# A change to a kernel

A Trainium2 kernel in raw Bass. Each change is traced through the code before it is run; then its result is given, and at the end why.

## The reference

~~~python
import numpy as np
import jax
import jax.numpy as jnp
def _softmax(x, axis=-1):
    return jax.nn.softmax(x, axis=axis)
def _gelu(x):
    return jax.nn.gelu(x, approximate=True)
def _silu(x):
    return jax.nn.silu(x)
def _sigmoid(x):
    return jax.nn.sigmoid(x)
def _layernorm(x, axis=-1, eps=1e-05):
    m = jnp.mean(x, axis=axis, keepdims=True)
    v = jnp.var(x, axis=axis, keepdims=True)
    return (x - m) / jnp.sqrt(v + eps)
def _scatter_add(tgt, idx, src, axis=0):
    return tgt.at[idx].add(src)
def _segment_sum(src, seg, n):
    return jax.ops.segment_sum(src, seg, n)
kernel_name = 'mk_recurrent_d1_jaxref_r4_983f5b'
def setup_inputs(seed: int=0):
    np.random.seed(seed)
    _w = jnp.asarray
    def _L0_attn_setup():
        import jax, jax.numpy as jnp
        import numpy as np
        N_HEADS = 16
        WINDOW = 128
        EPS = 1e-06
        NEG_INF = -1e+30
        def _l2norm(t):
            n = jnp.sqrt(jnp.sum(t * t, axis=-1, keepdims=True))
            return t / jnp.maximum(n, EPS)
        key = jax.random.key(seed)
        ks = jax.random.split(key, 5)
        B, T, D = (2, 512, 256)
        scale = 1.0 / np.sqrt(D)
        return {'x': jax.random.normal(ks[0], (B, T, D), dtype=jnp.float32), 'Wq': jax.random.normal(ks[1], (D, D), dtype=jnp.float32) * scale, 'Wk': jax.random.normal(ks[2], (D, D), dtype=jnp.float32) * scale, 'Wv': jax.random.normal(ks[3], (D, D), dtype=jnp.float32) * scale, 'Wo': jax.random.normal(ks[4], (D, D), dtype=jnp.float32) * scale}
    _L0_attn_in = _L0_attn_setup()
    def _L0_ffn_setup():
        import jax, jax.numpy as jnp
        import numpy as np
        BLOCK = 16
        _GRID = jnp.array([0.0, 0.5, 1.0, 1.5, 2.0, 3.0, 4.0, 6.0], dtype=jnp.float32)
        _MID = jnp.array([0.25, 0.75, 1.25, 1.75, 2.5, 3.5, 5.0], dtype=jnp.float32)
        def fp4_quant_dequant(x):
            shape = x.shape
            xb = x.reshape(shape[:-1] + (shape[-1] // BLOCK, BLOCK))
            scale = jnp.max(jnp.abs(xb), axis=-1, keepdims=True) / 6.0
            scale = jnp.maximum(scale, jnp.float32(1e-12))
            xn = xb / scale
            idx = jnp.searchsorted(_MID, jnp.abs(xn))
            q = _GRID[idx] * jnp.sign(xn) * scale
            return q.reshape(shape)
        def fp4_linear(x, w):
            xq = fp4_quant_dequant(x)
            wq = fp4_quant_dequant(w)
            return jnp.einsum('bsk,nk->bsn', xq, wq)
        key = jax.random.key(seed)
        k1, k2, k3, k4 = jax.random.split(key, 4)
        H, I = (256, 704)
        x = jax.random.normal(k1, (4, 1024, H), dtype=jnp.float32)
        w_gate = jax.random.normal(k2, (I, H), dtype=jnp.float32) * 0.02
        w_up = jax.random.normal(k3, (I, H), dtype=jnp.float32) * 0.02
        w_down = jax.random.normal(k4, (H, I), dtype=jnp.float32) * 0.02
        return {'x': x, 'w_gate': w_gate, 'w_up': w_up, 'w_down': w_down}
    _L0_ffn_in = _L0_ffn_setup()
    _d = {'L0_attn_x': _L0_attn_in['x'], 'L0_attn_Wq': _L0_attn_in['Wq'], 'L0_attn_Wk': _L0_attn_in['Wk'], 'L0_attn_Wv': _L0_attn_in['Wv'], 'L0_attn_Wo': _L0_attn_in['Wo'], 'L0_ffn_w_gate': _L0_ffn_in['w_gate'], 'L0_ffn_w_up': _L0_ffn_in['w_up'], 'L0_ffn_w_down': _L0_ffn_in['w_down']}
    _x0 = _d['L0_attn_x']
    _d['L0_attn_x'] = jax.random.normal(jax.random.fold_in(jax.random.key(seed), 1), (2, 2048, 256), dtype=_x0.dtype)
    del _x0
    return _d
def reference(L0_attn_x, L0_attn_Wq, L0_attn_Wk, L0_attn_Wv, L0_attn_Wo, L0_ffn_w_gate, L0_ffn_w_up, L0_ffn_w_down):
    def _L0_attn_ref(x, Wq, Wk, Wv, Wo):
        import jax, jax.numpy as jnp
        import numpy as np
        N_HEADS = 16
        WINDOW = 128
        EPS = 1e-06
        NEG_INF = -1e+30
        def _l2norm(t):
            n = jnp.sqrt(jnp.sum(t * t, axis=-1, keepdims=True))
            return t / jnp.maximum(n, EPS)
        B, T, D = x.shape
        H, hd = (N_HEADS, D // N_HEADS)
        def proj(W):
            return jnp.einsum('btd,ed->bte', x, W).reshape(B, T, H, hd).transpose(0, 2, 1, 3)
        q = _l2norm(proj(Wq))
        k = _l2norm(proj(Wk))
        v = proj(Wv)
        attn = jnp.einsum('bhqd,bhkd->bhqk', q, k)
        pos = jnp.arange(T)
        rel = pos[None, :] - pos[:, None]
        mask = (rel < 0) | (rel >= WINDOW)
        base = jnp.linspace(0.0, 1.0, H, dtype=x.dtype)
        slopes = jnp.power(jnp.asarray(2.0, x.dtype), -(8.0 * base))
        alibi = -jnp.abs(rel).astype(x.dtype)[None, :, :] * slopes[:, None, None]
        bias = jnp.where(mask[None, :, :], jnp.asarray(NEG_INF, x.dtype), alibi)
        attn = jax.nn.softmax(attn + bias[None], axis=-1)
        out = jnp.einsum('bhqk,bhkd->bhqd', attn, v)
        out = out.transpose(0, 2, 1, 3).reshape(B, T, D)
        return jnp.einsum('btd,ed->bte', out, Wo)
    def _L0_ffn_ref(x, w_gate, w_up, w_down):
        import jax, jax.numpy as jnp
        import numpy as np
        BLOCK = 16
        _GRID = jnp.array([0.0, 0.5, 1.0, 1.5, 2.0, 3.0, 4.0, 6.0], dtype=jnp.float32)
        _MID = jnp.array([0.25, 0.75, 1.25, 1.75, 2.5, 3.5, 5.0], dtype=jnp.float32)
        def fp4_quant_dequant(x):
            shape = x.shape
            xb = x.reshape(shape[:-1] + (shape[-1] // BLOCK, BLOCK))
            scale = jnp.max(jnp.abs(xb), axis=-1, keepdims=True) / 6.0
            scale = jnp.maximum(scale, jnp.float32(1e-12))
            xn = xb / scale
            idx = jnp.searchsorted(_MID, jnp.abs(xn))
            q = _GRID[idx] * jnp.sign(xn) * scale
            return q.reshape(shape)
        def fp4_linear(x, w):
            xq = fp4_quant_dequant(x)
            wq = fp4_quant_dequant(w)
            return jnp.einsum('bsk,nk->bsn', xq, wq)
        gate = fp4_linear(x, w_gate)
        y = fp4_linear(x, w_up)
        h = jax.nn.silu(gate) * y
        return fp4_linear(h, w_down)
    x = L0_attn_x
    xn = _layernorm(x, axis=-1)
    s = _L0_attn_ref(xn, L0_attn_Wq, L0_attn_Wk, L0_attn_Wv, L0_attn_Wo)
    g = _silu(_L0_ffn_ref(xn, L0_ffn_w_gate, L0_ffn_w_up, L0_ffn_w_down))
    x = x + s * g
    return x
_drawn_inputs = setup_inputs
def setup_inputs(seed=0):
    import zlib
    import numpy as np
    out = dict(_drawn_inputs(seed))
    spreads = {}
    factors = {'L0_attn_Wq': 8.0,
     'L0_attn_Wk': 8.0,
     'L0_attn_Wv': 8.0,
     'L0_attn_Wo': 8.0,
     'L0_ffn_w_gate': 8.0,
     'L0_ffn_w_up': 8.0,
     'L0_ffn_w_down': 8.0}
    for name, (base, spread) in spreads.items():
        noise = np.random.default_rng([zlib.crc32(name.encode()), seed]).standard_normal(out[name].shape)
        drawn = base * np.exp(spread * noise) if base else spread * noise
        out[name] = jnp.asarray(drawn.astype(out[name].dtype))
    for name, factor in factors.items():
        out[name] = (out[name] * factor).astype(out[name].dtype)
    return out
~~~

## The kernel

This version passes the check below. Parts that the changes do not touch are left out, as marked.

~~~python
import math
from contextlib import ExitStack
import numpy as np
import concourse.bass as bass
from concourse import mybir
F32, F32R, F16, I32 = mybir.dt.float32, mybir.dt.float32r, mybir.dt.float16, mybir.dt.int32
ALU = mybir.AluOpType
ACT = mybir.ActivationFunctionType
AX = mybir.AxisListType.X
P = 128
BATCH, SEQ, D = 2, 2048, 256
HEADS, HD = 16, 16
FF = 704
QB = 16
TILES = BATCH * SEQ // P
TPB = SEQ // P
KT = D // P
FT = math.ceil(FF / P)
FP = FT * P
HALF = FF // 2
GU_ROWS = 2 * FF // P
LN_EPS, NORM_EPS, SCALE_MIN = 1e-5, 1e-6, 1e-12
STEP_BITS = 0x40800000
MAGIC_A, MAGIC_B = 1.5 * 2**21, 1.5 * 2**22
TIE = 1.0 + 2.0**-22
RSQRT_SEED = 1597463007.0
BIAS_CENTRE = 80
X_GROUP = 4
X_RING = 16
# ... lines 30 to 35 stand in the diff
    with ctx:
        def sb(name, shape, dt=F32):
            return ctx.enter_context(nc.sbuf_tensor(name, shape, dt))
        def sem(name):
            return ctx.enter_context(nc.semaphore(name))
        x_all = sb("x_all", [P, X_RING, D])
        ident = sb("ident", [P, P])
        ident16 = sb("ident16", [P, P], F16)
        wproj = [sb(f"wproj_{p}", [P, KT, 4 * D], F32R) for p in ("hi", "lo")]
# ... lines 45 to 51 stand in the diff
        qk_stack = sb("qk_stack", [P, 2 * HEADS, 4, HD], F16)
        qk_sq = sb("qk_sq", [P, 2 * HEADS, HD])
        qk_raw = sb("qk_raw", [P, 2 * HEADS, HD])
        qk_unit = sb("qk_unit", [P, 2 * HEADS, HD])
        stats = sb("stats", [P, 6])
        moments = [sb(f"moments{i}", [P, 2]) for i in range(3)]
        NS = 2 * HEADS + 1
        ss = sb("ss", [P, NS])
        rsq = [sb(f"rsq{i}", [P, NS]) for i in range(2)]
        newton = sb("newton", [P, NS])
        rstd = sb("rstd", [P, 3])
        xn = [sb(f"xn{i}", [P, D]) for i in range(2)]
        xq = [sb(f"xq{i}", [P, D]) for i in range(2)]
        class Scratch:
            def __init__(self, tag, width):
                self.amax = sb(f"{tag}_amax", [P, width // QB])
                self.scale = sb(f"{tag}_scale", [P, width // QB])
                self.wide = sb(f"{tag}_wide", [P, width // QB])
                self.rscale = sb(f"{tag}_rscale", [P, width // QB])
                self.norm = sb(f"{tag}_norm", [P, width])
                self.magic = sb(f"{tag}_magic", [P, width])
        sx, sh = Scratch("sx", D), Scratch("sh", FF)
        xnT = [[sb(f"xnT{p}{i}", [P, KT, P], F32R) for p in ("hi", "lo")] for i in range(2)]
        xqT = [[sb(f"xqT{p}{i}", [P, KT, P], F32R) for p in ("hi", "lo")] for i in range(2)]
        gate = [sb(f"gate{i}", [P, HALF]) for i in range(2)]
        h_raw = [sb(f"h_raw{i}", [P, FF]) for i in range(2)]
        h_q = [sb(f"h_q{i}", [P, FP]) for i in range(2)]
        hT = [sb(f"hT_{p}", [P, FT, P], F32R) for p in ("hi", "lo")]
        ffn_gate = [sb(f"ffn_gate{i}", [P, D]) for i in range(FG_BUFS)]
        pv_t = sb("pv_t", [P, HEADS // 4, P])
        den = sb("den", [P, HEADS])
# ... lines 83 to 89 stand in the diff
        esem = {e: sem(f"s_{e}") for e in ENG}
        s_load = {n: sem(f"s_load_{n}") for n in
                  ["wproj", "wg", "wu", "wd", "keyfac", "ident", *[f"x{i}" for i in range(X_LOADS)]]}
        s_store = [sem(f"s_store{i}") for i in range(Y_BUFS)]
        at = {("load", n): (s, 16) for n, s in s_load.items()}
        steps = {e: [] for e in [*ENG, "sync"]}
        fresh = {e: [] for e in ENG}
        def step(eng, fn, waits=(), name=None):
            fresh[eng].append((fn, [w for w in waits if w is not None], name))
        held = {e: {} for e in ENG}
        def settle(order={}):
            for eng, queued in fresh.items():
                groups, group = {}, []
                for s in queued:
                    group.append(s)
                    if s[2] is not None:
                        groups[s[2][0]] = groups.get(s[2][0], []) + group
                        if eng not in order:
                            steps[eng] += group
                        group = []
                assert not group
                if eng in order:
                    for label in order[eng].split():
                        if label[0] == "<":
                            steps[eng] += held[eng].pop(label[1:], [])
                            held[eng][label[1:]] = groups.pop(label[1:], [])
                        else:
                            steps[eng] += groups.pop(label, [])
                    assert not groups, (eng, list(groups))
                queued.clear()
        def emit(eng, engine):
            for fn, waits, name in steps[eng]:
# ... lines 122 to 126 left out
        def v(fn, waits=(), name=None): step("dve", fn, waits, name)
        def a(fn, waits=(), name=None): step("act", fn, waits, name)
        def g(fn, waits=(), name=None): step("pool", fn, waits, name)
        def pe(fn, waits=(), name=None): step("pe", fn, waits, name)
        bank_reader = [None] * BANKS
        turn = [0]
        def take(last_reader):
            b = turn[0] % BANKS
            turn[0] += 1
            free, bank_reader[b] = bank_reader[b], last_reader
            return bank[b], free
# ... lines 138 to 141 left out
        def quantise(tag, t, src, dst, s, src_ready, dst_free, mul):
            width = src.shape[1]
            n = width // QB
            amax, scale, wide, rscale = (z[:, 0:n] for z in (s.amax, s.scale, s.wide, s.rscale))
            norm, magic = s.norm[:, 0:width], s.magic[:, 0:width]
            k = lambda w: (f"{w}.{tag}", t)
            v(lambda e: e.tensor_reduce(amax, blocks(src), AX, ALU.max, apply_absolute_value=True),
              [src_ready, s.free], k("amax"))
            v(lambda e: e.tensor_scalar(scale, amax, 1.0 / 6.0, SCALE_MIN, ALU.mult, ALU.max),
              [k("amax")], k("scale"))
            v(lambda e: e.tensor_scalar(wide, scale, TIE, None, ALU.mult), [k("scale")], k("wide"))
            v(lambda e: e.reciprocal(rscale, wide), [k("wide")], k("rscale"))
            step(mul, lambda e: e.tensor_tensor(blocks(norm), blocks(src), per_block(rscale, n), ALU.mult),
                 [k("rscale")], k("norm"))
            v(lambda e: e.tensor_scalar(magic.bitcast(I32), norm.bitcast(I32), STEP_BITS, None,
                                        ALU.bitwise_and), [k("norm")], k("bits"))
            a(lambda e: e.activation(magic, magic, ACT.Copy, bias=MAGIC_B, scale=MAGIC_A),
              [k("bits")], k("magic"))
            step(mul, lambda e: e.tensor_tensor(norm, norm, magic, ALU.add), [k("magic")], k("up"))
            step(mul, lambda e: e.tensor_tensor(norm, norm, magic, ALU.subtract), [k("up")], k("grid"))
            step(mul, lambda e: e.tensor_tensor(blocks(dst), blocks(norm), per_block(scale, n), ALU.mult),
                 [k("grid"), dst_free], k("q"))
            s.free = k("q")
        sx.free = sh.free = None
        def transpose_split(tag, t, srcs, hi, lo, src_ready, dst_free):
            cols = P * len(srcs)
            b, free = take((f"lo.{tag}", t))
            for j, s in enumerate(srcs):
                pe(lambda e, j=j, s=s: e.transpose(b[:, j * P:(j + 1) * P], s, ident[:]),
                   [*src_ready, ("load", "ident"), free] if j == 0 else (),
                   (f"tr.{tag}", t) if j == len(srcs) - 1 else None)
            a(lambda e: e.activation(hi, b[:, 0:cols], ACT.Copy), [(f"tr.{tag}", t), dst_free], (f"hi.{tag}", t))
            v(lambda e: e.tensor_tensor(lo, b[:, 0:cols], hi.bitcast(F32), ALU.subtract),
              [(f"hi.{tag}", t)], (f"lo.{tag}", t))
        def product(out, lhs, rhs, lo, hi, kts, waits, name, free):
            terms = [(0, 0), (0, 1), (1, 0)]
            n = 0
            for kt in range(kts):
                for i, j in terms:
                    first, last = n == 0, n == kts * 3 - 1
                    pe(lambda e, i=i, j=j, kt=kt, first=first, last=last:
                       e.matmul(out, lhs[i][:, kt, :], rhs[j][:, kt, lo:hi], start=first, stop=last),
                       [*waits, free] if first else (), name if last else None)
# ... lines 185 to 235 stand in the diff
        flat = lambda z: z[:].rearrange("p k n -> p (k n)")
        per_head = lambda z, n: z.rearrange("p (h o) -> p h o", o=1).to_broadcast([P, n, HD])
        def ln_stats(t):
            m = moments[t % 3]
            v(lambda e: e.bn_stats(stats[:], x_all[:, t % X_RING, :]),
              [("load", f"x{t // X_GROUP}"), since(t - 1, "moments")], ("stats", t))
            v(lambda e: e.bn_aggr(m[:], stats[:]), [("stats", t)], ("moments", t))
            v(lambda e: e.tensor_scalar(ss[:, 2 * HEADS:NS], m[:, 1:2], LN_EPS, None, ALU.add),
              [("moments", t)], ("var", t))
        def keep_rstd(t, r, ready):
            v(lambda e: e.tensor_copy(rstd[:, t % 3:t % 3 + 1], r), [ready], ("rstd", t))
        def x_norm(t):
            m = moments[t % 3]
            v(lambda e: e.tensor_scalar(xn[t % 2][:], x_all[:, t % X_RING, :], m[:, 0:1],
                                        rstd[:, t % 3:t % 3 + 1], ALU.subtract, ALU.mult),
              [("rstd", t), since(t - 2, "tr.xn")], ("xn", t))
            quantise("x", t, xn[t % 2][:], xq[t % 2][:], sx, ("xn", t), since(t - 2, "tr.xq"), "dve")
        def x_transposes(t):
            transpose_split("xn", t, [xn[t % 2][:, k * P:(k + 1) * P] for k in range(KT)],
                            *map(flat, xnT[t % 2]), [("xn", t)], since(t - 2, "v_mm"))
            transpose_split("xq", t, [xq[t % 2][:, k * P:(k + 1) * P] for k in range(KT)],
                            *map(flat, xqT[t % 2]), [("q.x", t)], since(t - 2, "up_mm1"))
        def projections(t):
# ... lines 259 to 265 stand in the diff
            a(lambda e: e.activation(qk_raw[:], qk, ACT.Copy), [since(t - 1, "unit")], ("qk_raw", t))
            v(lambda e: e.tensor_reduce(ss[:, 0:2 * HEADS], qk_sq[:], AX, ALU.add), [("qk_sq", t)], ("ss_raw", t))
            v(lambda e: e.tensor_scalar(ss[:, 0:2 * HEADS], ss[:, 0:2 * HEADS], NORM_EPS**2, None, ALU.max),
              [("ss_raw", t)], ("ss", t))
            more = t + 2 < TILES
            if more:
                ln_stats(t + 2)
            n = NS if more else 2 * HEADS
            r, done = rsqrt("rs", t, ss[:, 0:n], n, [("ss", t), since(t + 2, "var")])
            if more:
                keep_rstd(t + 2, r[:, 2 * HEADS:NS], done)
            unit = qk_unit[:]
            v(lambda e: e.tensor_tensor(unit, qk_raw[:], per_head(r[:, 0:2 * HEADS], 2 * HEADS), ALU.mult),
              [done, ("qk_raw", t), since(t - 1, "hi_k2")], ("unit", t))
            q_, k_ = slice(0, HEADS), slice(HEADS, 2 * HEADS)
            hi = qk_stack[:, :, 0, :]
            a(lambda e: e.activation(hi, unit, ACT.Copy), [("unit", t), since(t - 1, "kT_mm")], ("hi_qk", t))
            v(lambda e: e.tensor_tensor(qk_stack[:, q_, 2, :], unit[:, q_], hi[:, q_], ALU.subtract),
              [("hi_qk", t)], ("lo_q", t))
            v(lambda e: e.tensor_tensor(qk_stack[:, k_, 1, :], unit[:, k_], hi[:, k_], ALU.subtract),
              [("hi_qk", t)], ("lo_k", t))
# ... lines 287 to 296 stand in the diff
                    ("kT", HEADS, k_slots[:, t % K_SLOTS], [("lo_k", t), ("hi_k2", t)], since(t - K_SLOTS, "scores3"))):
                b, free = take((nm, t))
                b16 = b[:].bitcast(F16).rearrange("p (h n) -> p h n", n=P)
                for pr in range(HEADS // 2):
                    src = qk_stack[:, h0 + 2 * pr:h0 + 2 * pr + 2, :, :].rearrange("p h s d -> p (h s d)")
# ... lines 302 to 308 stand in the diff
            return (0 if own < prev else 1), slice(lo, hi + 1, hi - lo)
        def scores(j, grp):
            own, pair = halves(j)
            first = j % TPB == 0
            older = (f"exp{grp - 1}", j) if grp else since(j - 1, "exp3")
            for n in range(GRP):
                e_, b_ = divmod(n, 2)
                head = grp * GRP + n
                r = slice(64 * b_, 64 * b_ + 3 * HD)
# ... lines 318 to 322 left out
                pe(lambda e, out=out, keys=keys, qs=qs: e.matmul(out, keys, qs, start=True, stop=True),
                   [("qT", j), ("kT", j), older] if n == 0 else (), (f"scores{grp}", j) if n == GRP - 1 else None)
            side = slice(own, own + 1) if first else slice(0, 2)
            src = sc[:, :, :, side, :].rearrange("p b e h q -> p (b e) h q")
            dst = probs[j % P_BUFS][:, grp, :, side, :]
            a(lambda e: e.activation(dst, src, ACT.Exp),
              [(f"scores{grp}", j), since(j - P_BUFS, "pv") or ("lo.wd4", 0)], (f"exp{grp}", j))
            own_p = probs[j % P_BUFS][:, grp, :, own, :]
            prev_p = probs[j % P_BUFS][:, grp, :, 1 - own, :]
            g(lambda e: e.affine_select(out=own_p, in_=own_p, compare_op=ALU.is_ge, fill=0.0, base=0,
                                        pattern=[[0, GRP], [-1, P]], channel_multiplier=1),
              [(f"exp{grp}", j)], (f"mask_own{grp}", j))
            if not first:
                g(lambda e: e.affine_select(out=prev_p, in_=prev_p, compare_op=ALU.is_gt, fill=0.0, base=0,
                                            pattern=[[0, GRP], [1, P]], channel_multiplier=-1),
                  [(f"exp{grp}", j)], (f"mask_prev{grp}", j))
        def attend(i):
            last = i % TPB == TPB - 1
            b, free = take(("pv_t", i))
            own = halves(i)[0]
            waits = [("v_own", i), ("mask_own3", i), free]
            if not last:
                nxt = 1 - halves(i + 1)[0]
                waits += [("v_next", i + 1), ("mask_prev3", i + 1)]
            for grp in range(4):
                for part in range(1 if last else 2):
                    for n in range(GRP):
# ... lines 350 to 354 left out
                        pe(lambda e, n=n, grp=grp, pr=pr, va=va, part=part: e.matmul(
                            b[32 * n:32 * n + 32, grp * P:(grp + 1) * P], va, pr,
                            start=part == 0, stop=part == 1 or last),
                           waits, ("pv", i) if done else None)
# ... lines 359 to 361 left out
        def normalise(i):
            b, free = take(("att", i))
# ... lines 364 to 374 left out
        def output(i):
            bo, free = take(("gated", i))
# ... lines 377 to 380 left out
            g(lambda e: e.tensor_tensor(yb[:], yb[:], x_all[:, i % X_RING, :], ALU.add), [("gated", i)], ("y", i))
# ... lines 382 to 384 left out
            nxt = i // X_GROUP + X_RING // X_GROUP
            if i % X_GROUP == X_GROUP - 1 and nxt < X_LOADS:
                load(f"x{nxt}", *xg(nxt), [("y", i)])
        def gate_up(t, half):
            lo, hi = half * HALF, (half + 1) * HALF
            bg, free = take((f"silu{half}", t))
            product(bg[:, 0:HALF], xqT[t % 2], wgu, lo, hi, KT, [("lo.xq", t), ("lo.wgu18", 0)],
                    (f"gate_mm{half}", t), free)
            bu, free = take((f"h{half}", t))
            product(bu[:, 0:HALF], xqT[t % 2], wgu, FF + lo, FF + hi, KT, (), (f"up_mm{half}", t), free)
            a(lambda e: e.activation(gate[half][:], bg[:, 0:HALF], ACT.Silu),
              [(f"gate_mm{half}", t), since(t - 1, f"h{half}")], (f"silu{half}", t))
            v(lambda e: e.tensor_tensor(h_raw[t % 2][:, lo:hi], bu[:, 0:HALF], gate[half][:], ALU.mult),
              [(f"silu{half}", t), (f"up_mm{half}", t), since(t - 2, "norm.h")], (f"h{half}", t))
        def h_quantise(t):
            quantise("h", t, h_raw[t % 2][:], h_q[t % 2][:, 0:FF], sh, ("h1", t), since(t - 2, "tr.h1"), "pool")
        def h_transposes(t):
            for part, (k0, k1) in enumerate(((0, 4), (4, FT))):
                transpose_split(f"h{part}", t, [h_q[t % 2][:, k * P:(k + 1) * P] for k in range(k0, k1)],
                                *[z[:, k0:k1, :].rearrange("p k n -> p (k n)") for z in hT],
                                [("q.h", t), ("pad_h", t % 2)], since(t - 1, "down_mm"))
        def down(t):
            b, free = take(("down", t))
            product(b[:, 0:D], hT, wdn, 0, D, FT, [("lo.h1", t), ("lo.wd4", 0)], ("down_mm", t), free)
            fg = ffn_gate[t % FG_BUFS][:]
            a(lambda e: e.activation(fg, b[:, 0:D], ACT.Copy), [("down_mm", t), since(t - FG_BUFS, "gated")], ("down", t))
        def down_silu(t):
            fg = ffn_gate[t % FG_BUFS][:]
            a(lambda e: e.activation(fg, fg, ACT.Silu), [("down", t)], ("ffn_gate", t))
        for t in (0, 1):
            ln_stats(t)
# ... lines 416 to 479 stand in the diff
            if 0 <= t - 4:
                output(t - 4)
            if 0 <= t - 1 < TILES:
                scores(t - 1, 0)
            if t < TILES:
                gate_up(t, 0)
            if 0 <= t - 1 < TILES:
                h_transposes(t - 1)
# ... lines 488 to 494 left out
            if t + 1 < TILES:
                x_transposes(t + 1)
            if t + 2 < TILES:
                x_norm(t + 2)
            if 0 <= t - 1 < TILES:
                down(t - 1)
                scores(t - 1, 2)
            if 0 <= t - 2 < TILES:
                down_silu(t - 2)
            if 0 <= t - 3 < TILES:
                normalise(t - 3)
            if t < TILES:
                stack_transposes(t)
            if 0 <= t - 1 < TILES:
                scores(t - 1, 3)
# ... lines 510 to 515 stand in the diff
        for eng in ENG:
            n = 0
            for _, _, name in steps[eng]:
                if name is not None:
                    n += 1
                    at[name] = (esem[eng], n)
        with nc.Block() as block:
            @block.tensor
            def _(e): emit("pe", e)
            @block.vector
            def _(e): emit("dve", e)
            @block.scalar
            def _(e): emit("act", e)
            @block.gpsimd
            def _(e): emit("pool", e)
            @block.sync
            def _(e):
                emit("sync", e)
                for i in range(Y_BUFS):
                    e.wait_ge(s_store[i], 16 * len(range(i, TILES, Y_BUFS)))
def kernel(L0_attn_x, L0_attn_Wq, L0_attn_Wk, L0_attn_Wv, L0_attn_Wo, L0_ffn_w_gate, L0_ffn_w_up, L0_ffn_w_down):
# ... lines 537 to 543 stand in the diff
            [np.asarray(w).T for w in (L0_attn_Wq, L0_attn_Wk, L0_attn_Wv, L0_attn_Wo)], axis=1)),
        "wg": np.ascontiguousarray(L0_ffn_w_gate),
        "wu": np.ascontiguousarray(L0_ffn_w_up),
        "wd": np.ascontiguousarray(L0_ffn_w_down),
        "key_factors": np.exp(-slopes * offset).astype(np.float32),
        "identity": np.eye(P, dtype=np.float32),
    }
    nc = bacc.Bacc("TRN2", target_bir_lowering=False, num_devices=1)
    aps = [nc.dram_tensor(n, v.shape, mybir.dt.from_np(v.dtype), kind="ExternalInput").ap() for n, v in arrays.items()]
    out = nc.dram_tensor("out", (BATCH * SEQ, D), F32, kind="ExternalOutput").ap()
    build(nc, *aps, out)
    r = run_bass_kernel_spmd(nc, [arrays], core_ids=[0])
    return r.results[0]["out"].reshape(BATCH, SEQ, D)
~~~

## The check

Each version is built for the chip and then run in the instruction-level simulator with its race detector on. The run must end, and the outputs must be finite and agree with the reference within bounds. A version can fail by a data race, a semaphore race, a deadlock, NaN or inf, wrong values, a read of memory that it has not written, or a refusal by the build. The simulator fills memory that was never written with NaN and refuses most reads of bytes that still belong to an earlier tile. The race detector takes semaphore waits and drains, with what follows from them, as order. Queue order serves between TensorE's matmuls and transposes, except in the row-tile case below; on another engine it does not order a compute instruction's write after an earlier compute instruction's read, whatever the distance. It also counts as data races, when nothing orders them, two engines on one PSUM bank and 32-partition quadrant, reads included; two matmuls from different row tiles of one tiling mode into one bank and quadrant; and two Pool instructions in which different Q7 cores both read or both write the same 16 partitions, the cores being counted from each operand's start partition. A wait on an engine's compute instruction covers its earlier compute instructions. Most reads of SBUF or PSUM bytes last written under another tensor's name are refused, padding included.

## Change 1, to the kernel above

~~~diff
--- before.py
+++ after.py
@@ -30,6 +30,7 @@
 P_BUFS, Q_SLOTS, K_SLOTS, V_SLOTS, Y_BUFS, FG_BUFS = 3, 4, 2, 4, 3, 4
 X_LOADS = TILES // X_GROUP
 GRP = 4
+GU_LOTS = [(0, 3, "dve"), (3, 5, "pool"), (5, 7, "dve"), (7, 9, "pool"), (9, GU_ROWS, "dve")]
 BANKS = 6
 def build(nc, x_d, wproj_d, wg_d, wu_d, wd_d, keyfac_d, ident_d, out_d):
     ctx = ExitStack()
@@ -45,7 +46,8 @@
         wgu = [sb(f"wgu_{p}", [P, KT, 2 * FF], F32R) for p in ("hi", "lo")]
         wdn = [sb(f"wdn_{p}", [P, FT, D], F32R) for p in ("hi", "lo")]
         keyfac = sb("keyfac", [P, 2, HEADS])
-        probs = [sb(f"probs{i}", [P, HEADS // GRP, GRP, 2, P]) for i in range(P_BUFS)]
+        probs_all = sb("probs", [P, P_BUFS, HEADS // GRP, GRP, 2, P])
+        probs = [probs_all[:, i] for i in range(P_BUFS)]
         q_slots = sb("q_slots", [P, Q_SLOTS, HEADS // 2, P], F16)
         k_slots = sb("k_slots", [P, K_SLOTS, HEADS // 2, P], F16)
         vals = sb("vals", [P, V_SLOTS, 2, HEADS, 32])
@@ -83,7 +85,7 @@
         att = sb("att", [P, D])
         attT = [sb(f"attT_{p}", [P, KT, P], F32R) for p in ("hi", "lo")]
         y = [sb(f"y{i}", [P, D]) for i in range(Y_BUFS)]
-        stage = [b[:].rearrange("p a b c d -> p (a b c d)") for b in probs]
+        stage = probs_all[:].rearrange("p i a b c d -> p (i a b c d)")
         sc = ctx.enter_context(nc.psum_tensor("scores", [P, 2, 2, 2, P], F32))
         bank = [ctx.enter_context(nc.psum_tensor(f"bank{i}", [P, 512], F32)) for i in range(BANKS)]
         ENG = {"pe": nc.tensor, "dve": nc.vector, "act": nc.scalar, "pool": nc.gpsimd}
@@ -185,51 +187,55 @@
                     n += 1
         def rsqrt(tag, t, src, n, ready):
             k = lambda w: (f"{w}.{tag}", t)
-            r0, r1, tmp = rsq[0][:, 0:n], rsq[1][:, 0:n], newton[:, 0:n]
-            v(lambda e: e.tensor_scalar(r0.bitcast(I32), src.bitcast(I32), -0.5, RSQRT_SEED,
+            y0, z, tmp = rsq[0][:, 0:n], rsq[1][:, 0:n], newton[:, 0:n]
+            c = 3.0 / 8.0
+            v(lambda e: e.tensor_scalar(y0.bitcast(I32), src.bitcast(I32), -0.5, RSQRT_SEED,
                                         ALU.mult, ALU.add), ready, k("seed"))
-            cur, other, prev = r0, r1, k("seed")
-            for i in range(3):
-                v(lambda e, c=cur: e.tensor_tensor(tmp, c, c, ALU.mult), [prev], k(f"sq{i}"))
-                v(lambda e: e.scalar_tensor_tensor(tmp, tmp, -0.5, src, ALU.mult, ALU.mult),
-                  [k(f"sq{i}")], k(f"hx{i}"))
-                v(lambda e, c=cur, o=other: e.scalar_tensor_tensor(o, tmp, 1.5, c, ALU.add, ALU.mult),
-                  [k(f"hx{i}")], k(f"it{i}"))
-                cur, other, prev = other, cur, k(f"it{i}")
-            return cur, prev
+            v(lambda e: e.tensor_tensor(tmp, y0, y0, ALU.mult), [k("seed")], k("rs1"))
+            v(lambda e: e.tensor_tensor(tmp, tmp, src, ALU.mult), [k("rs1")], k("rs2"))
+            v(lambda e: e.scalar_tensor_tensor(tmp, tmp, -10.0 / 3.0, tmp, ALU.add, ALU.mult), [k("rs2")], k("rs3"))
+            v(lambda e: e.scalar_tensor_tensor(z, tmp, 5.0, y0, ALU.add, ALU.mult), [k("rs3")], k("rs4"))
+            v(lambda e: e.tensor_tensor(tmp, z, z, ALU.mult), [k("rs4")], k("rs5"))
+            v(lambda e: e.scalar_tensor_tensor(tmp, tmp, -0.5 * c**3, src, ALU.mult, ALU.mult), [k("rs5")], k("rs6"))
+            v(lambda e: e.scalar_tensor_tensor(y0, tmp, 1.5 * c, z, ALU.add, ALU.mult), [k("rs6")], k("root"))
+            return y0, k("root")
         def sync(fn, waits=()):
             steps["sync"].append((fn, list(waits), None))
         def load(name, dst, src, waits=()):
             sync(lambda e: e.dma_start(dst, src).then_inc(s_load[name], 16), waits)
-        stage_raw = stage[0][:, 0:GU_ROWS * D]
-        stage_dn = stage[2][:, 0:2 * FF]
-        stage_proj = stage[2][:, 2 * FF:2 * FF + KT * 4 * D]
+        n_gu, n_dn, n_pr = GU_ROWS * D, 2 * FF, KT * 4 * D
+        cuts = np.cumsum([0, n_gu, n_gu, n_dn, n_dn, n_pr, 4 * n_gu // QB, 4 * n_dn // QB])
+        gu_raw, gu_magic, dn_raw, dn_magic, pr_raw, gu_small, dn_small = (
+            stage[:, c0:c1] for c0, c1 in zip(cuts, cuts[1:]))
         xg = lambda i: (x_all[:, i * X_GROUP % X_RING:i * X_GROUP % X_RING + X_GROUP, :],
                         x_d[i * X_GROUP * P:(i + 1) * X_GROUP * P, :].rearrange("(t p) d -> p t d", p=P))
         load("x0", *xg(0))
-        load("ident", ident[:], ident_d)
+        load("wproj", pr_raw.rearrange("p (k n) -> p k n", k=KT), wproj_d.rearrange("(k p) n -> p k n", p=P))
         half_rows = FF // P
         rest = FF - half_rows * P
-        raw_t = stage_raw.rearrange("p (r d) -> p r d", d=D)
+        raw_t = gu_raw.rearrange("p (r d) -> p r d", d=D)
         load("wg", raw_t[:, 0:half_rows, :], wg_d[0:half_rows * P, :].rearrange("(r p) d -> p r d", p=P))
         load("wg", raw_t[0:rest, half_rows, :], wg_d[half_rows * P:FF, :])
         load("wu", raw_t[rest:P, half_rows, :], wu_d[0:P - rest, :])
         load("wu", raw_t[:, half_rows + 1:GU_ROWS, :], wu_d[P - rest:FF, :].rearrange("(r p) d -> p r d", p=P))
         at[("load", "wg")] = (s_load["wg"], 32)
         at[("load", "wu")] = (s_load["wu"], 32)
-        load("wproj", stage_proj.rearrange("p (k n) -> p k n", k=KT), wproj_d.rearrange("(k p) n -> p k n", p=P))
-        load("wd", stage_dn.rearrange("p (r f) -> p r f", f=FF), wd_d.rearrange("(r p) f -> p r f", p=P))
-        load("keyfac", keyfac[:], keyfac_d)
+        load("wd", dn_raw.rearrange("p (r f) -> p r f", f=FF), wd_d.rearrange("(r p) f -> p r f", p=P))
         for i in range(1, X_RING // X_GROUP):
             load(f"x{i}", *xg(i))
+        for n, dst, src in (("ident", ident, ident_d), ("keyfac", keyfac, keyfac_d)):
+            steps["act"].append((lambda e, n=n, dst=dst, src=src: e.dma_start(dst[:], src).then_inc(s_load[n], 16),
+                                 [], None))
         g(lambda e: e.memset(qk_stack[:, :, 3, :], 0.0), (), ("pad_stack", 0))
         g(lambda e: e.memset(vals[:, :, :, :, HD:32], 0.0), (), ("pad_vals", 0))
         for i in range(2):
             g(lambda e, i=i: e.memset(h_q[i][:, FF:FP], 0.0), (), ("pad_h", i))
             g(lambda e, i=i: e.memset(wdn[i][:, FT - 1, :].bitcast(F32), 0.0), (), ("pad_wdn", i))
-        v(lambda e: e.tensor_copy(ident16[:], ident[:]), [("load", "ident")], ("ident16", 0))
+        a(lambda e: e.activation(ident16[:], ident[:], ACT.Copy), [("load", "ident")], ("ident16", 0))
         for s in range(V_SLOTS):
-            v(lambda e, s=s: e.tensor_copy(vals[:, s, :, :, HD], keyfac[:]),
+            g(lambda e, s=s: e.tensor_copy(vals[:, s, 0, :, HD], keyfac[:, 0]),
+              [("pad_vals", 0), ("load", "keyfac")], ("ones", s))
+            g(lambda e, s=s: e.tensor_tensor(vals[:, s, 1, :, HD], keyfac[:, 0], keyfac[:, 1], ALU.mult),
               [("pad_vals", 0), ("load", "keyfac")], ("ones", s))
         def since(t, name):
             return (name, t) if 0 <= t < TILES else None
@@ -259,7 +265,7 @@
             xT = xnT[t % 2]
             b, free = take(("qk_raw", t))
             product(b[:], xT, wproj, 0, 2 * D, KT, [("lo.xn", t), ("lo.wproj", KT - 1)], ("qk_mm", t), free)
-            bv, free = take(("v_next", t))
+            bv, free = take(("v_own", t))
             product(bv[:, 0:D], xT, wproj, 2 * D, 3 * D, KT, (), ("v_mm", t), free)
             qk = b[:].rearrange("p (h d) -> p h d", d=HD)
             a(lambda e: e.activation(qk_sq[:], qk, ACT.Square), [("qk_mm", t), since(t - 1, "ss_raw")], ("qk_sq", t))
@@ -287,10 +293,11 @@
             a(lambda e: e.activation(qk_stack[:, q_, 1, :], unit[:, q_], ACT.Copy), (), ("hi_q2", t))
             a(lambda e: e.activation(qk_stack[:, k_, 2, :], unit[:, k_], ACT.Copy), (), ("hi_k2", t))
             val = bv[:, 0:D].rearrange("p (h d) -> p h d", d=HD)
-            for j, nm in enumerate(("v_own", "v_next")):
-                v(lambda e, j=j: e.tensor_tensor(vals[:, t % V_SLOTS, j, :, 0:HD], val,
-                                                 per_head(keyfac[:, j, :], HEADS), ALU.mult),
-                  [("v_mm", t), ("ones", t % V_SLOTS), since(t - V_SLOTS, "pv")], (nm, t))
+            mine, nxt = (vals[:, t % V_SLOTS, j, :, 0:HD] for j in range(2))
+            v(lambda e: e.tensor_tensor(mine, val, per_head(keyfac[:, 0], HEADS), ALU.mult),
+              [("v_mm", t), ("ones", t % V_SLOTS), since(t - V_SLOTS, "pv")], ("v_own", t))
+            g(lambda e: e.tensor_tensor(nxt, mine, per_head(keyfac[:, 1], HEADS), ALU.mult),
+              [("v_own", t)], ("v_next", t))
         def stack_transposes(t):
             for nm, h0, dst, waits, old in (
                     ("qT", 0, q_slots[:, t % Q_SLOTS], [("lo_q", t), ("hi_q2", t)], since(t - Q_SLOTS + 1, "scores3")),
@@ -302,7 +309,10 @@
                     pe(lambda e, pr=pr, src=src, b16=b16: e.transpose(b16[:, pr, :], src, ident16[:]),
                        [*waits, ("pad_stack", 0), ("ident16", 0), free] if pr == 0 else (),
                        (nm + "_mm", t) if pr == HEADS // 2 - 1 else None)
-                v(lambda e, dst=dst, b16=b16: e.tensor_copy(dst, b16), [(nm + "_mm", t), old], (nm, t))
+                if nm == "qT":
+                    v(lambda e, dst=dst, b16=b16: e.tensor_copy(dst, b16), [(nm + "_mm", t), old], (nm, t))
+                else:
+                    a(lambda e, dst=dst, b16=b16: e.activation(dst, b16, ACT.Copy), [(nm + "_mm", t), old], (nm, t))
         def halves(j):
             own, prev = j % Q_SLOTS, (j - 1) % Q_SLOTS
             lo, hi = min(own, prev), max(own, prev)
@@ -416,64 +426,70 @@
             r, done = rsqrt("ln", t, ss[:, 2 * HEADS:NS], 1, [("var", t)])
             keep_rstd(t, r, done)
         x_norm(0)
+        for kt in range(KT):
+            raw = pr_raw.rearrange("p (k n) -> p k n", k=KT)[:, kt, :]
+            a(lambda e, kt=kt, raw=raw: e.activation(wproj[0][:, kt, :], raw, ACT.Copy), [("load", "wproj")], ("hi.wproj", kt))
+            v(lambda e, kt=kt, raw=raw: e.tensor_tensor(wproj[1][:, kt, :], raw, wproj[0][:, kt, :].bitcast(F32),
+                                                       ALU.subtract), [("hi.wproj", kt)], ("lo.wproj", kt))
+        x_norm(1)
         class Staging:
             free = None
-        wst = Staging()
-        n_gu, n_dn = GU_ROWS * D, 2 * FF
-        small = stage[1][:, n_gu:n_gu + 4 * (n_gu // QB)].rearrange("p (a n) -> p a n", a=4)
-        wst.amax, wst.scale, wst.wide, wst.rscale = (small[:, i, :] for i in range(4))
-        magic_rows = (stage[0].shape[1] - n_gu) // D
-        wst.magic = stage[0][:, n_gu:n_gu + magic_rows * D]
-        lots = [(r, min(r + magic_rows, GU_ROWS)) for r in range(0, GU_ROWS, magic_rows)]
-        for i, (r0, r1) in enumerate(lots):
-            wst.norm = stage[1][:, r0 * D:r1 * D]
-            raw = stage_raw[:, r0 * D:r1 * D]
-            quantise("wgu", i, raw, raw, wst, ("load", "wg") if r1 * P <= FF else ("load", "wu"), None, "dve")
+            def __init__(self, raw, magic, small, c0, c1):
+                self.norm, self.magic = raw[:, c0:c1], magic[:, c0:c1]
+                small = small.rearrange("p (a n) -> p a n", a=4)[:, :, c0 // QB:c1 // QB]
+                self.amax, self.scale, self.wide, self.rscale = (small[:, i, :] for i in range(4))
+        settle()
+        lots = [f"wgu{i}" for i in range(len(GU_LOTS))]
+        for lot, (r0, r1, mul) in zip(lots, GU_LOTS):
+            s = Staging(gu_raw, gu_magic, gu_small, r0 * D, r1 * D)
+            quantise(lot, 0, s.norm, s.norm, s, ("load", "wg") if r1 * P <= FF else ("load", "wu"), None, mul)
+        s = Staging(dn_raw, dn_magic, dn_small, 0, n_dn)
+        quantise("wd", 0, s.norm, s.norm, s, ("load", "wd"), None, "pool")
+        settle({"dve": """amax.wgu0 scale.wgu0 wide.wgu0 rscale.wgu0 norm.wgu0 amax.wgu1 bits.wgu0 scale.wgu1
+                          wide.wgu1 rscale.wgu1 up.wgu0 grid.wgu0 q.wgu0 bits.wgu1
+                          amax.wgu2 scale.wgu2 wide.wgu2 rscale.wgu2 norm.wgu2 amax.wgu3 bits.wgu2 scale.wgu3
+                          wide.wgu3 rscale.wgu3 up.wgu2 grid.wgu2 q.wgu2 bits.wgu3
+                          amax.wgu4 scale.wgu4 wide.wgu4 rscale.wgu4 norm.wgu4 amax.wd bits.wgu4 scale.wd
+                          wide.wd rscale.wd up.wgu4 grid.wgu4 q.wgu4 bits.wd""",
+                "act": """magic.wgu0 magic.wgu1 magic.wgu2 magic.wgu3 magic.wgu4 magic.wd"""})
+        x_transposes(0)
         for kt in range(KT):
             for r0 in range(0, GU_ROWS, 4):
                 r1 = min(r0 + 4, GU_ROWS)
+                ready = [(f"q.{lot}", 0) for lot, (a0, a1, _) in zip(lots, GU_LOTS) if a0 < r1 and r0 < a1]
                 transpose_split(f"wgu{kt}{r0}", 0, [raw_t[:, r, kt * P:(kt + 1) * P] for r in range(r0, r1)],
-                                *[z[:, kt, r0 * P:r1 * P] for z in wgu], [("q.wgu", len(lots) - 1)], None)
-        for kt in range(KT):
-            raw = stage_proj.rearrange("p (k n) -> p k n", k=KT)[:, kt, :]
-            a(lambda e, kt=kt, raw=raw: e.activation(wproj[0][:, kt, :], raw, ACT.Copy), [("load", "wproj")], ("hi.wproj", kt))
-            v(lambda e, kt=kt, raw=raw: e.tensor_tensor(wproj[1][:, kt, :], raw, wproj[0][:, kt, :].bitcast(F32),
-                                                       ALU.subtract), [("hi.wproj", kt)], ("lo.wproj", kt))
-        wst.norm, wst.magic = stage[1][:, 0:n_dn], stage[1][:, n_dn:2 * n_dn]
-        quantise("wd", 0, stage_dn, stage_dn, wst, ("load", "wd"), None, "dve")
-        dq_t = stage_dn.rearrange("p (r f) -> p r f", f=FF)
-        for k0 in range(0, FT, 2):
-            b, free = take((f"lo.wd{k0}", 0))
-            for j, (k, r) in enumerate(((k, r) for k in (k0, k0 + 1) for r in range(2))):
-                w = min(P, FF - k * P)
-                pe(lambda e, j=j, k=k, r=r, w=w, b=b: e.transpose(
-                    b[0:w, j * P:(j + 1) * P], dq_t[:, r, k * P:k * P + w], ident[:]),
-                   [("q.wd", 0), free] if j == 0 else (), (f"tr.wd{k0}", 0) if j == 3 else None)
-            part = lambda k: (min(P, FF - k * P), slice((k - k0) * D, (k - k0 + 1) * D))
-            for k in (k0, k0 + 1):
-                w, c = part(k)
-                a(lambda e, k=k, w=w, c=c, b=b: e.activation(wdn[0][0:w, k, :], b[0:w, c], ACT.Copy),
-                  [(f"tr.wd{k0}", 0), ("pad_wdn", 1)], (f"hi.wd{k}", 0))
-            for k in (k0, k0 + 1):
-                w, c = part(k)
-                v(lambda e, k=k, w=w, c=c, b=b: e.tensor_tensor(
-                    wdn[1][0:w, k, :], b[0:w, c], wdn[0][0:w, k, :].bitcast(F32), ALU.subtract),
-                  [(f"hi.wd{k0 + 1}", 0)], (f"lo.wd{k0}", 0))
-        x_transposes(0)
+                                *[z[:, kt, r0 * P:r1 * P] for z in wgu], ready, None)
         settle()
+        def down_weights():
+            dq_t = dn_raw.rearrange("p (r f) -> p r f", f=FF)
+            for k0 in range(0, FT, 2):
+                b, free = take((f"lo.wd{k0}", 0))
+                for j, (k, r) in enumerate(((k, r) for k in (k0, k0 + 1) for r in range(2))):
+                    w = min(P, FF - k * P)
+                    pe(lambda e, j=j, k=k, r=r, w=w, b=b: e.transpose(
+                        b[0:w, j * P:(j + 1) * P], dq_t[:, r, k * P:k * P + w], ident[:]),
+                       [("q.wd", 0), free] if j == 0 else (), (f"tr.wd{k0}", 0) if j == 3 else None)
+                part = lambda k: (min(P, FF - k * P), slice((k - k0) * D, (k - k0 + 1) * D))
+                for k in (k0, k0 + 1):
+                    w, c = part(k)
+                    a(lambda e, k=k, w=w, c=c, b=b: e.activation(wdn[0][0:w, k, :], b[0:w, c], ACT.Copy),
+                      [(f"tr.wd{k0}", 0), ("pad_wdn", 1)], (f"hi.wd{k}", 0))
+                for k in (k0, k0 + 1):
+                    w, c = part(k)
+                    v(lambda e, k=k, w=w, c=c, b=b: e.tensor_tensor(
+                        wdn[1][0:w, k, :], b[0:w, c], wdn[0][0:w, k, :].bitcast(F32), ALU.subtract),
+                      [(f"hi.wd{k0 + 1}", 0)], (f"lo.wd{k0}", 0))
         ORDER = {
-            "dve": """stats moments var ss_raw ss v_own seed.rs v_next sq0.rs gated hx0.rs
-                      it0.rs lo.h0 sq1.rs lo.h1 hx1.rs it1.rs sq2.rs hx2.rs it2.rs unit rstd
+            "dve": """stats moments var ss_raw ss v_own seed.rs gated rs1.rs <up.x rs2.rs <grid.x
+                      rs3.rs <q.x rs4.rs rs5.rs rs6.rs root.rs unit rstd lo.h0 lo.h1
                       h0 h1 amax.h scale.h lo_q wide.h lo_k rscale.h
-                      xn amax.x scale.x lo.xn wide.x lo.xq rscale.x norm.x bits.x bits.h den att
-                      qT kT lo.att up.x grid.x q.x""",
-            "act": """<exp3 qk_sq qk_raw exp0 hi.h0 hi.h1 silu0 silu1 ffn_gate
-                      hi_qk exp1 pv_t hi_q2 hi_k2 hi.xn hi.xq exp2 magic.h magic.x down hi.att""",
-            "pool": """<mask_own2 <mask_prev2 <mask_own3 <mask_prev3 y mask_own0 mask_prev0
+                      xn amax.x scale.x lo.xn wide.x lo.xq rscale.x bits.h norm.x bits.x den att
+                      qT lo.att""",
+            "act": """<exp3 qk_sq qk_raw exp0 hi.h0 hi.h1 hi_qk silu0 silu1 ffn_gate
+                      exp1 pv_t hi_q2 hi_k2 hi.xn hi.xq exp2 magic.h magic.x kT down hi.att""",
+            "pool": """<mask_own2 <mask_prev2 <mask_own3 <mask_prev3 v_next y mask_own0 mask_prev0
                        norm.h mask_own1 mask_prev1 up.h grid.h q.h""",
         }
-        x_norm(1)
-        settle()
         for t in range(TILES + 4):
             if t < TILES:
                 projections(t)
@@ -510,6 +526,9 @@
             if 0 <= t - 3 < TILES:
                 att_transposes(t - 3)
             settle(ORDER)
+            if t == 0:
+                down_weights()
+                settle()
         for eng in ENG:
             for group in held[eng].values():
                 steps[eng] += group
@@ -537,7 +556,7 @@
     import concourse.bacc as bacc
     from concourse.bass_utils import run_bass_kernel_spmd
     slopes = 2.0 ** (-8.0 * np.linspace(0.0, 1.0, HEADS))
-    offset = np.arange(P)[:, None, None] + P * np.arange(2)[None, :, None] - BIAS_CENTRE
+    offset = np.stack([np.arange(P) - BIAS_CENTRE, np.full(P, P)], axis=1)[:, :, None]
     arrays = {
         "x": np.ascontiguousarray(L0_attn_x).reshape(BATCH * SEQ, D),
         "wproj": np.ascontiguousarray(np.concatenate(
~~~

### Trace

1. The hunks in order.
- GU_LOTS: five row lots, (0,3) to (9,11), on DVE and Pool.
- `probs`: one tensor `probs_all`, with three views.
- `stage`: one flat view of it.
- `rsqrt`: one cubic step and one Newton step in `rsq[0]`, `rsq[1]`, `newton`.
- Staging: regions cut by `cuts`; `ident` and `keyfac` loaded from the ACT queue; `ident16` made on ACT; the `vals` ones column made on Pool.
- `projections`: bank reader is now `v_own`; `v_next` is on Pool, computed from `mine`.
- `kT` copy moves to ACT.
- Setup: wproj split early, lots quantised in an order, wd transposes moved after trip 0.
- ORDER: `up.x`, `grid.x`, `q.x` held on DVE; `lo.h0`, `lo.h1` later.
- Host: second key factor becomes exp(-slope*128).

2. Does the staging fit? GU_ROWS = 1408/128 = 11, n_gu = 2816, n_dn = 1408, n_pr = 2*1024 = 2048. The sum is 2*2816 + 2*1408 + 2048 + 704 + 352 = 11552 elements. `probs_all` has 3*4*4*2*128 = 12288. Seven slices meet seven names, and the SBUF total does not grow here.

3. Is `rsqrt` right? With w = src*y0², z = y0*(w² - 10w/3 + 5), which is 8/3 of the cubic step y0*(15 - 10w + 3w²)/8. With c = 3/8, the last lines give c*z*(1.5 - 0.5*src*(c*z)²). A seed error near 3.4% becomes about 1e-4, then about 1e-8. Each step waits on the previous one. The result now lies in `rsq[0]`, which `seed.rs` of the next tile rewrites. That seed waits on `("ss", t)`, a DVE instruction later than `unit` and `rstd` of the previous tile, so those reads are covered.

4. Loads. `wg` and `wu` each reach 32 with two DMAs. Lot (5,7) waits only on `wu`, yet partitions 0 to 63 of row 5 come from `wg`. `amax.wgu0` stands earlier on DVE and waits on `("load", "wg")`; that wait orders the read. The ACT-issued loads have their own semaphores at 16 and no named step, so the ACT count is unchanged.

5. Setup order. For dve lots the list carries amax, scale, wide, rscale, norm, bits, up, grid, q; for pool lots and wd it carries amax, scale, wide, rscale, bits. All labels appear, so `assert not groups` holds. Is there a cycle? `bits.wgu1` waits for Pool `norm.wgu1`, which needs `rscale.wgu1`, earlier on DVE. `bits.wgu3` waits for `norm.wgu3`, behind `q.wgu1`, which needs `magic.wgu1` after `bits.wgu1`. `bits.wd` waits for `norm.wd`, behind `q.wgu3`. All go forward.

6. Transposes of wgu. Rows 0 to 3 wait on lots 0 and 1, rows 4 to 7 on lots 1, 2 and 3, rows 8 to 10 on lots 3 and 4. Each list covers its rows. The last tag is `wgu18`, which `gate_up` waits on.

7. Are staged bytes still read when `exp0` of tile 0 writes `probs`? Scores of tile 0 come in trip 1, after `down_weights`. The first three tiles wait on `("lo.wd4", 0)`. That stands behind `hi.wd5`, then `tr.wd4` on PE, behind every wgu transpose and behind `q.wd`. DVE, ACT and Pool staging reads are covered through it. The bank readers met by `down_weights` are all emitted by trip 0's settle, so PE is not blocked by a later step.

8. Held x steps. `x_norm(t+2)` in trip t leaves up, grid and q to trip t+1, where `<q.x` precedes `lo.xq`, fed by `x_transposes(t+2)`. `q.x` of tile 1 is emitted in setup for trip 0. The next `amax.x` waits on `s.free`, the previous `q.x`, and stands after it. No cycle, no scratch overwrite.

9. The `kT` move. ACT reads PSUM as F16 and writes F16 in SBUF, which the Trainium skill's PSUM page permits for a read at element alignment. The bank's reader name is still `("kT", t)`, now an ACT count. It waits on `kT_mm` and the `scores3` of two tiles earlier. ACT `hi_qk`, moved ahead of `silu0`, needs `unit`, which precedes `lo.h0` on DVE.

10. `v_next` on Pool. Both operands are in SBUF. It waits on `v_own`, which waited on `pv` of tile t-4, so the write into slot t%4 is safe by transitivity. Does `v_own(t+4)` overwrite `mine` while `v_next(t)` reads it? It waits on `pv(t)`, which waits on Pool `mask_own3(t)`, later than `v_next(t)` on Pool. A wait on it covers the read. Both "ones" steps share a name; the later count wins and covers the earlier.

11. Values of the factors. Before, the second factor was exp(-slope*(p + 128 - 80)); at p = 0 and slope 1 it is exp(-48), about 1.4e-21, normal in fp32. Now `np.full(P, P)` gives exp(-slope*128), and `.astype(np.float32)` follows. `slopes` begins at 2**0 = 1. exp(-128) is 2.6e-56, below the smallest fp32 subnormal, 1.4e-45. So `keyfac[:, 1, 0]` is exactly 0. Head 1 has slope 0.691 and exp(-88.4), about 4e-39: subnormal but nonzero. Head 15 is fine.

12. Does the zero matter, when `mine` holds up to exp(80)? 5.5e34 times 0 is 0, not exp(-48). Both `nxt` of head 0 and its ones column, `keyfac[:, 0] * keyfac[:, 1]`, are zero for every slot. The previous-side mask keeps query > key, so query 127 of a tile should use keys 0 to 126 of the next tile. For head 0, key 127 has factor exp(-47) and next key 0 has exp(-48), a relative weight of e^-1. All next keys together hold about 37% of the softmax at query 127, about 14% at 126, 5% at 125, moved somewhat by q·k in [-1, 1]. These are dropped from numerator and denominator alike. The own denominator stays near exp(-47), nonzero, so no NaN arises.

13. Size of the error. Weights are scaled by 8, so v has a spread near 8 and Wo entries near 0.5. At query 127, 16 dims are off by a few units each, which puts s off by several units, then multiplied by a silu gate of order ten. This holds for 30 of 32 tiles (all but each batch's last). The affected rows are few, so a norm over the whole output would be off by only a few percent; the check's bounds are not printed. Rows at the tile edges are plainly wrong.

14. Weighing. No race, cycle or build refusal was found in the printed lines. The underflow in head 0's `keyfac[:, 1]` is certain on every schedule, gives finite results, and breaks attention across tile borders. Wrong values are forecast; the remaining doubt is how loose the bounds are.

Verdict before the run: it gives wrong values (chance of passing: 12 in 100).

### Result

The version gave wrong values.

~~~text
output 0 (2, 2048, 256): relative error 3.323e-02 (under 2e-2 is asked for); farthest at (1, 639, 44): -2294.814208984375 for -1173.2310791015625
~~~

## Trying a fix

Step 11 found it, and step 12 its reach: row 639 of batch 1 is query 127 of its tile (639 = 4*128 + 127), where dropped next-tile keys weigh most. The repair must reach exp(-128*slope) through representable factors; two multiplications by exp(-64*slope) keep `v_next` on Pool.

~~~diff
--- before.py
+++ after.py
@@ -237,5 +237,7 @@
               [("pad_vals", 0), ("load", "keyfac")], ("ones", s))
             g(lambda e, s=s: e.tensor_tensor(vals[:, s, 1, :, HD], keyfac[:, 0], keyfac[:, 1], ALU.mult),
-              [("pad_vals", 0), ("load", "keyfac")], ("ones", s))
+              [("pad_vals", 0), ("load", "keyfac")], ("half_ones", s))
+            g(lambda e, s=s: e.tensor_tensor(vals[:, s, 1, :, HD], vals[:, s, 1, :, HD], keyfac[:, 1], ALU.mult),
+              [("half_ones", s)], ("ones", s))
         def since(t, name):
             return (name, t) if 0 <= t < TILES else None
@@ -298,5 +300,7 @@
               [("v_mm", t), ("ones", t % V_SLOTS), since(t - V_SLOTS, "pv")], ("v_own", t))
             g(lambda e: e.tensor_tensor(nxt, mine, per_head(keyfac[:, 1], HEADS), ALU.mult),
-              [("v_own", t)], ("v_next", t))
+              [("v_own", t)], ("v_half", t))
+            g(lambda e: e.tensor_tensor(nxt, nxt, per_head(keyfac[:, 1], HEADS), ALU.mult),
+              [("v_half", t)], ("v_next", t))
         def stack_transposes(t):
             for nm, h0, dst, waits, old in (
@@ -488,5 +492,5 @@
             "act": """<exp3 qk_sq qk_raw exp0 hi.h0 hi.h1 hi_qk silu0 silu1 ffn_gate
                       exp1 pv_t hi_q2 hi_k2 hi.xn hi.xq exp2 magic.h magic.x kT down hi.att""",
-            "pool": """<mask_own2 <mask_prev2 <mask_own3 <mask_prev3 v_next y mask_own0 mask_prev0
+            "pool": """<mask_own2 <mask_prev2 <mask_own3 <mask_prev3 v_half v_next y mask_own0 mask_prev0
                        norm.h mask_own1 mask_prev1 up.h grid.h q.h""",
         }
@@ -557,5 +561,5 @@
     from concourse.bass_utils import run_bass_kernel_spmd
     slopes = 2.0 ** (-8.0 * np.linspace(0.0, 1.0, HEADS))
-    offset = np.stack([np.arange(P) - BIAS_CENTRE, np.full(P, P)], axis=1)[:, :, None]
+    offset = np.stack([np.arange(P) - BIAS_CENTRE, np.full(P, P // 2)], axis=1)[:, :, None]
     arrays = {
         "x": np.ascontiguousarray(L0_attn_x).reshape(BATCH * SEQ, D),
~~~

For head 0, exp(-64) is a normal fp32 number, and the product at key 0 runs exp(80), exp(16), exp(-48). Values and ones column get the same two factors. Each second multiplication waits on the first under its own name, and `v_half` stands in the Pool order, so the counts and `assert not groups` should hold. No tile grows. The remaining risk is a second error hidden under 3.323e-02, or a fault in left-out lines; neither looks likely. Chance of passing: 91 in 100.

The patched version passed the check.

The pass confirms that restoring head 0's next-tile weight brings the output within bounds; the patched version was not run on a chip. It cures the fault and keeps `v_next` on Pool, at the price of one more Pool multiplication and wait per tile and per slot. "The repair must reach exp(-128*slope)" is too strong: a direct exp(-slope*(p + 48)) on unscaled values would serve. No hunk was tested alone.

## Why change 1 failed

Where a product is needed as a nonzero value, each factor of it must itself be nonzero in fp32; the range of the product does not help once a part is zero. The rule follows from `.astype(np.float32)` on the host array. Before the change the exponents were summed first, `P * np.arange(2)` less `BIAS_CENTRE`, and each copy of the values took its whole factor in one multiplication. A chip would be harmed too: the zero is already in the input array.

The trace in hindsight. The forecast of wrong values was right, by the real cause. Steps 11 and 12 decided it: the weight lost at query 127 recounts to 0.582/1.582, about 37%, and 14% and 5% at 126 and 125 hold too. Step 13 rested on unprinted bounds; the message settles that doubt, 3.323e-02 against 2e-2, and bears out "off by only a few percent". Its farthest element is off by about 1122, a tail case of the sizes estimated there. The failing run ended with comparable finite values, and the patched version passed with the rest of the schedule as it was, which fits the no-race and no-cycle closings of steps 4 to 10.

To carry over. When a change splits one exponential factor into a product of two, evaluate each part alone at the steepest slope in its stored dtype; a part that rounds to zero cannot be rescued by a large partner.
